# A change to a kernel

A Trainium2 kernel in raw Bass. Each change is traced through the code before it is run; then its result is given, and at the end why.

## The inputs

From the reference program:

~~~python
kernel_name = 'mk_seq_preln_d1_jaxref_r8_fe7940'
_drawn_inputs = setup_inputs
def setup_inputs(seed: int=0):
    np.random.seed(seed)
    _w = jnp.asarray
    def _L0_attn_setup():
        import jax, jax.numpy as jnp
        import numpy as np
        EMBED_DIM = 128
        NUM_HEADS = 16
        HEAD_DIM = EMBED_DIM // NUM_HEADS
        key = jax.random.key(seed)
        k1, k2, k3 = jax.random.split(key, 3)
        inputs = jax.random.normal(k1, (4, 256, EMBED_DIM), dtype=jnp.float32)
        rotation_params = jax.random.normal(k2, (NUM_HEADS, HEAD_DIM), dtype=jnp.float32)
        entangle_params = jax.random.normal(k3, (NUM_HEADS, HEAD_DIM), dtype=jnp.float32)
        return {'inputs': inputs, 'rotation_params': rotation_params, 'entangle_params': entangle_params}
    _L0_attn_in = _L0_attn_setup()
    def _L0_ffn_setup():
        import jax, jax.numpy as jnp
        import numpy as np
        def _bitlinear(x, w_latent):
            scale = jax.lax.stop_gradient(jnp.clip(jnp.mean(jnp.abs(w_latent), axis=1, keepdims=True), 1e-05, None))
            tern = jnp.clip(jnp.round(w_latent / scale), -1.0, 1.0)
            w = w_latent + jax.lax.stop_gradient(tern - w_latent)
            return x @ (w * scale).T
        key = jax.random.key(seed)
        ks = jax.random.split(key, 6)
        dim, hidden, rank = (128, 512, 16)
        B, S = (4, 512)
        x = jax.random.normal(ks[0], (B, S, dim), dtype=jnp.float32)
        w_fc = 0.02 * jax.random.normal(ks[1], (hidden, dim), dtype=jnp.float32)
        w_proj = 0.02 * jax.random.normal(ks[2], (dim, hidden), dtype=jnp.float32)
        u = 0.02 * jax.random.normal(ks[3], (hidden, rank), dtype=jnp.float32)
        v = 0.02 * jax.random.normal(ks[4], (rank, dim), dtype=jnp.float32)
        fast_b = jax.random.normal(ks[5], (rank, rank), dtype=jnp.float32)
        gate = jnp.float32(0.05)
        return {'x': x, 'fast_b': fast_b, 'w_fc': w_fc, 'w_proj': w_proj, 'u': u, 'v': v, 'gate': gate}
    _L0_ffn_in = _L0_ffn_setup()
    _d = {'L0_attn_inputs': _L0_attn_in['inputs'], 'L0_attn_rotation_params': _L0_attn_in['rotation_params'], 'L0_attn_entangle_params': _L0_attn_in['entangle_params'], 'L0_ffn_fast_b': _L0_ffn_in['fast_b'], 'L0_ffn_w_fc': _L0_ffn_in['w_fc'], 'L0_ffn_w_proj': _L0_ffn_in['w_proj'], 'L0_ffn_u': _L0_ffn_in['u'], 'L0_ffn_v': _L0_ffn_in['v'], 'L0_ffn_gate': _L0_ffn_in['gate']}
    _x0 = _d['L0_attn_inputs']
    _d['L0_attn_inputs'] = jax.random.normal(jax.random.fold_in(jax.random.key(seed), 1), (4, 1024, 128), dtype=_x0.dtype)
    del _x0
    return _d
def setup_inputs(seed=0):
    import zlib
    import numpy as np
    out = dict(_drawn_inputs(seed))
    spreads = {}
    factors = {'L0_ffn_fast_b': 8.0,
     'L0_ffn_w_fc': 5.756,
     'L0_ffn_w_proj': 4.62,
     'L0_ffn_u': 8.0,
     'L0_ffn_v': 8.0}
    for name, (base, spread) in spreads.items():
        noise = np.random.default_rng([zlib.crc32(name.encode()), seed]).standard_normal(out[name].shape)
        drawn = base * np.exp(spread * noise) if base else spread * noise
        out[name] = jnp.asarray(drawn.astype(out[name].dtype))
    for name, factor in factors.items():
        out[name] = (out[name] * factor).astype(out[name].dtype)
    return out
~~~

## The kernel

This version passes the check below.

~~~python
from contextlib import ExitStack
import concourse.bass as bass
from concourse import mybir
F32, BF16, I32 = mybir.dt.float32, mybir.dt.bfloat16, mybir.dt.int32
ACT = mybir.ActivationFunctionType
ALU = mybir.AluOpType
AX_X = mybir.AxisListType.X
B, T, C, H = 4, 1024, 128, 16
D = C // H
P = 128
TILES = T // P
HG = 4
GROUPS = B * H // HG
STEPS = GROUPS // 2
HALF = 512
PARTS = 6
ROWS = 6 * D
SROWS = ROWS + 3
VW = 32
HID, RANK = 512, 16
HC = HID // P
FT = 2
EPS = 1e-5
SHIFT_LIMIT = 40.0
MAGIC = float(0x5F3759DF)
WARM_UP = 24
SPLIT_TILES = 6
ST = SPLIT_TILES * P
BOUNDS = 1 + B * H
TAIL = TILES // 2
LAG = 4
def build(nc, x_in, rot, ent, fast_b, w_fc, w_proj, u_in, v_in, gate, out):
    q_dram = nc.dram_tensor("q_scratch", (C, 6, B * T), BF16, kind="Internal").ap()
    k_dram = nc.dram_tensor("k_scratch", (C, 6, B * T), BF16, kind="Internal").ap()
    shift_dram = nc.dram_tensor("shift_scratch", (B * H, 3, T), BF16, kind="Internal").ap()
    with ExitStack() as ctx:
        def sb(name, shape, dt=F32):
            return ctx.enter_context(nc.sbuf_tensor(name, shape, dt))
        def sem(name):
            return ctx.enter_context(nc.semaphore(name))
        psum = ctx.enter_context(nc.psum_tensor("psum", [P, 4096], F32))
        score_ps = [psum[:, 0:1024], psum[:, 1024:2048]]
        o_ps = psum[:, 2048:3072]
        aux_ps = psum[:, 3072:4096]
        X = sb("X", [P, B * TILES, C])
        XN = sb("XN", [P, B * TILES, C])
        staged = sb("staged", [P, SPLIT_TILES, C])
        split = sb("split", [P, PARTS, T], BF16)
        wx, rest_k, rest_q = (sb(n, [P, T]) for n in ("wx", "rest_k", "rest_q"))
        later = sb("later_split", [P, PARTS, ST], BF16)
        later_wx, later_k, later_q = (sb(n, [P, ST]) for n in ("later_wx", "later_rest_k", "later_rest_q"))
        bounds = sb("bounds", [P, BOUNDS])
        by_tile = sb("bounds_by_tile", [P, TILES, H])
        shift_rows = sb("shift_rows", [BOUNDS, 3, T], BF16)
        QT = [sb(f"QT{k}", [P, 2, T], BF16) for k in range(2)]
        KT = [sb(f"KT{k}", [P, 2, T], BF16) for k in range(2)]
        V = [sb(f"V{k}", [P, TILES, HG, VW]) for k in range(2)]
        E = sb("E", [P, 2, HG, T])
        o_sb = sb("o_sb", [P, T])
        att = sb("att", [P, TILES, HG, D])
        rden = sb("rden", [P, TILES, HG])
        bn = sb("bn", [P, B * TILES, 6])
        mv = sb("mv", [P, B * TILES, 2])
        var = sb("var", [P, B * TILES])
        rstd = sb("rstd", [P, B * TILES])
        nt = sb("nt", [P, B * TILES])
        nmr = sb("neg_mean_over_deviation", [P, B * TILES])
        fbn, fmv = sb("fbn", [P, FT, 6]), sb("fmv", [P, FT, 2])
        fvar, frstd, fnt = sb("fvar", [P, FT]), sb("frstd", [P, FT]), sb("fnt", [P, FT])
        fn = sb("fn", [P, FT, C])
        fT = sb("fT", [P, FT * P])
        relu = sb("relu", [P, HC, FT * P])
        relu2 = sb("relu2", [P, HC, FT * P])
        y = [sb(f"y{k}", [P, FT, C]) for k in range(2)]
        ident = sb("ident", [P, P])
        rot_c, ent_c, w_c = (sb(n, [P, 1]) for n in ("rot_c", "ent_c", "w_c"))
        rot_r, ent_r, w_r, wabs = (sb(n, [P, C]) for n in ("rot_r", "ent_r", "w_r", "w_abs"))
        credit = sb("credit", [P, 16])
        bmax = sb("bmax", [BOUNDS, 1])
        bneg = sb("bneg", [BOUNDS, 1])
        flag = sb("flag", [1, 1], I32)
        zrow = sb("zrow", [BOUNDS, T], BF16)
        weights = sb("weights", [P, 2, HID])
        wfc = weights[:, 0, :].rearrange("p (c n) -> p c n", c=HC)
        wpj = weights[:, 1, :]
        staged_w = sb("staged_weights", [P, HID])
        weights_T = sb("weights_T", [P, 2, HID])
        W1 = weights_T[:, 0, :]
        W2 = weights_T[:, 1, :].rearrange("p (c n) -> p c n", c=HC)
        wa, wb = sb("wa", [P, 512]), sb("wb", [P, 512])
        ws, wh = sb("ws", [P, HC]), sb("wh", [P, HC])
        wnh = sb("wnh", [P, HC])
        u_sb = sb("u_sb", [P, HC, RANK])
        v_sb = sb("v_sb", [RANK, C])
        fb_sb = sb("fb_sb", [RANK, RANK])
        fbT = sb("fbT", [RANK, RANK])
        fbv = sb("fbv", [RANK, C])
        uT = sb("uT", [RANK, HID])
        gate_c = sb("gate_c", [RANK, 1])
        low_rank = sb("low_rank", [P, HID])
        rmax = sb("rmax", [P, HG, TILES])
        nmax = sb("nmax", [HG * TILES, P])
        nres = sb("nres", [HG * TILES, P])
        nparts = sb("nparts", [HG * TILES, 3, P], BF16)
        s_x = [sem(f"s_x{b}") for b in range(B)]
        s_w = sem("s_weights_loaded")
        s_lw = sem("s_low_rank_weights_loaded")
        s_wc = sem("s_rot_ent_loaded")
        s_const = sem("s_constants")
        s_preset = sem("s_operands_preset")
        s_norm = sem("s_normed")
        s_xt = sem("s_x_transposed")
        s_split = sem("s_act_split")
        s_rest_k = sem("s_rest_k")
        s_rest_q = sem("s_rest_q")
        s_klow = sem("s_k_low_part")
        s_qlow = sem("s_q_low_part")
        s_parts = sem("s_parts_stored")
        s_stat = sem("s_statistics")
        s_sq = sem("s_squares")
        s_wsq = sem("s_weighted_squares")
        s_bt = sem("s_bounds_by_token")
        s_btt = sem("s_bounds_transposed")
        s_shr = sem("s_shift_rows")
        s_shift = sem("s_shift_stored")
        s_flag = sem("s_flag")
        s_lt = sem("s_low_rank_product")
        s_lr = sem("s_low_rank_copied")
        later_sems = [[sem(f"{m}_later_{n}") for n in ("staged", "transposed", "read", "split", "stored")]
                      for m in "sm"]
        s_qk = [sem(f"s_qk{k}") for k in range(2)]
        s_v = [sem(f"s_v{k}") for k in range(2)]
        s_S = sem("s_scores")
        s_E = sem("s_exps")
        s_pv = sem("s_pv")
        s_ev = sem("s_o_evacuated")
        s_to = sem("s_o_transposed")
        s_att = sem("s_attention_read")
        s_tail = sem("s_tail_products")
        s_tail_n = sem("s_tail_normed")
        s_tail_c = sem("s_tail_copied")
        s_tail_r = sem("s_tail_relu")
        s_tail_r2 = [sem(f"s_tail_relu2_{n}") for n in ("vector", "gpsimd")]
        s_tail_out = [sem(f"s_tail_out_stored{f}") for f in range(2)]
        s_wabs = sem("s_w_abs")
        s_tail_y = sem("s_tail_y")
        s_fTc = sem("s_ffn_transposed_copied")
        s_fn = sem("s_ffn_normed")
        s_fT = sem("s_ffn_transposed")
        s_fc = sem("s_ffn_hidden")
        s_relu = sem("s_ffn_relu")
        s_relu2 = sem("s_ffn_relu2")
        s_fp = sem("s_ffn_projected")
        s_y = sem("s_y")
        s_out = [sem(f"s_out_stored{k}") for k in range(2)]
        s_ws = sem("s_weights_staged")
        s_wt = sem("s_weights_transposed")
        s_wd = sem("s_weights_copied")
        c_pre, c_split, c_general, c_first, c_mid, c_weights, c_last, c_tail = (
            sem(f"c_{n}") for n in ("pre", "split", "general", "first", "mid", "weights", "last", "tail"))
        m_load = sem("m_operands_loaded")
        m_S = sem("m_scores")
        m_max = sem("m_max")
        m_t = sem("m_max_transposed")
        m_parts = sem("m_max_parts")
        m_store = sem("m_shift_stored")
        def load_parts(sp, group, k, done):
            for r in range(2):
                for dst, src in ((QT[k], q_dram), (KT[k], k_dram)):
                    heads = src.rearrange("(x r d) t n -> r x d t n", r=2, d=D)[r]
                    sp.dma_start(dst[64 * r:64 * r + ROWS, :, :],
                                 heads[bass.ds(2 * (group % 4), 2), :, :, bass.ds(T * (group // 4), T)]
                                 .rearrange("x d t n -> (d t) x n")).then_inc(done, 16)
        def load_shifts(sp, group, k, done):
            for r in range(2):
                rows = 64 * r + ROWS
                sp.dma_start(QT[k][rows:rows + 3, :, :],
                             shift_dram.rearrange("(x r) p n -> r p x n", r=2)[r, :, bass.ds(2 * group, 2), :]).then_inc(done, 16)
        PARTS_LOADED = 4 * 16
        LOADED = 6 * 16
        def out_rows(chunk):
            return out.rearrange("b t c -> (b t) c")[bass.ds(chunk * (FT * P), FT * P), :].rearrange("(t p) c -> p t c", p=P)
        def store_parts(sp, parts, tokens, done):
            q, x, n = parts[:, 0:3, :], parts[:, 3:6, :], parts.shape[2]
            sp.dma_start(k_dram[:, 0:3, tokens], x[:, 0:1, :].to_broadcast([P, 3, n])).then_inc(done, 16)
            sp.dma_start(k_dram[:, 3:5, tokens], x[:, 1:2, :].to_broadcast([P, 2, n])).then_inc(done, 16)
            sp.dma_start(k_dram[:, 5:6, tokens], x[:, 2:3, :]).then_inc(done, 16)
            sp.dma_start(q_dram[:, 0:3, tokens], q).then_inc(done, 16)
            sp.dma_start(q_dram[:, 3:5, tokens], q[:, 0:2, :]).then_inc(done, 16)
            sp.dma_start(q_dram[:, 5:6, tokens], q[:, 0:1, :]).then_inc(done, 16)
        def stage_later(pool, i, sems):
            is_staged, transposed = sems[0], sems[1]
            pool.wait_ge(transposed, i + 1)
            nc.gpsimd.tensor_copy(staged[:, :, :], XN[:, bass.ds(TILES + SPLIT_TILES * i, SPLIT_TILES), :]).then_inc(is_staged, 1)
        def transpose_later(pe, i, sems):
            is_staged, transposed = sems[0], sems[1]
            pe.wait_ge(is_staged, i + 1)
            for t in range(SPLIT_TILES):
                last = nc.tensor.transpose(aux_ps[:, P * t:P * (t + 1)], staged[:, t, :], ident[:, :])
            last.then_inc(transposed, 1)
        def split_later(dve, chain, i, sems):
            _, transposed, read, is_split, stored = sems
            x = aux_ps[:, 0:ST]
            dve.wait_ge(stored, 16 * PARTS * i + 16)
            dve.wait_ge(transposed, i + 2)
            chain.then(nc.vector.tensor_copy(later[:, 3, :], x))
            chain.link(nc.vector.tensor_scalar(later_wx[:, :], x, w_c[:, 0:1], None, ALU.mult))
            nc.vector.tensor_tensor(out=later_k[:, :], in0=x, in1=later[:, 3, :], op=ALU.subtract).then_inc(read, 1)
            chain.link(nc.vector.tensor_copy(later[:, 0, :], later_wx[:, :]))
            chain.then(nc.vector.tensor_tensor(out=later_q[:, :], in0=later_wx[:, :], in1=later[:, 0, :], op=ALU.subtract))
            dve.wait_ge(read, i + 2)
            chain.link(nc.vector.tensor_copy(later[:, 4, :], later_k[:, :]))
            chain.then(nc.vector.tensor_copy(later[:, 1, :], later_q[:, :]))
            chain.link(nc.vector.tensor_tensor(out=later[:, 5, :], in0=later_k[:, :], in1=later[:, 4, :], op=ALU.subtract))
            nc.vector.tensor_tensor(out=later[:, 2, :], in0=later_q[:, :], in1=later[:, 1, :],
                                    op=ALU.subtract).then_inc(is_split, 1)
        SPLIT_LINKS = 7
        def store_later(sp, i, sems):
            is_split, stored = sems[3], sems[4]
            sp.wait_ge(is_split, i + 1)
            store_parts(sp, later, bass.ds(T + ST * i, ST), stored)
        main_later, general_later = later_sems
        LATER = (B - 1) * TILES // SPLIT_TILES
        assert LATER == LAG
        block = ctx.enter_context(nc.Block())
        def squares(b):
            return E[:, 0, b, :].rearrange("p (t c) -> p t c", c=C)
        def weighted(b):
            return E[:, 1, b, :].rearrange("p (t c) -> p t c", c=C)
        tail_r = E[:, 0, :, :].rearrange("p h (u n) -> p (h u) n", n=HALF)
        tail_r2 = E[:, 1, :, :].rearrange("p h (u n) -> p (h u) n", n=HALF)
        tail_fn = XN[:, 0:TILES, :]
        tail_y = XN[:, TILES:2 * TILES, :]
        tail_fT = o_sb[:, :].rearrange("p (f n) -> p f n", f=2)
        def tail_t(f):
            return aux_ps[:, HALF * f:HALF * (f + 1)]
        def tail_h(f, c):
            return psum[:, 2048 * f + HALF * c:2048 * f + HALF * (c + 1)]
        def square_tail(engine, ops, n):
            engine.wait_ge(s_tail_r, n + 1)
            ops.tensor_tensor(out=tail_r2[:, n, :], in0=tail_r[:, n, :], in1=tail_r[:, n, :],
                              op=ALU.mult).then_inc(s_tail_r2[n % 2], 1)
        @block.sync
        def _(sp):
            for b in range(B):
                sp.dma_start(X[:, TILES * b:TILES * (b + 1), :],
                             x_in[b].rearrange("(t p) c -> p t c", p=P)).then_inc(s_x[b], 16)
                if b == 0:
                    sp.dma_start(rot_c[:, :], rot.rearrange("h (d o) -> (h d) o", o=1)).then_inc(s_wc, 16)
                    sp.dma_start(ent_c[:, :], ent.rearrange("h (d o) -> (h d) o", o=1)).then_inc(s_wc, 16)
                    for row, src in ((rot_r, rot), (ent_r, ent)):
                        sp.dma_start(row[:, :], src.rearrange("(a h) d -> a (h d)", a=1).to_broadcast([P, C])).then_inc(s_wc, 16)
                    sp.dma_start(u_sb[:, :, :], u_in.rearrange("(t p) r -> p t r", p=P)).then_inc(s_lw, 16)
                    sp.dma_start(v_sb[:, :], v_in).then_inc(s_lw, 16)
                    sp.dma_start(fb_sb[:, :], fast_b).then_inc(s_lw, 16)
                    sp.dma_start(gate_c[:, :], gate.rearrange("(a b) -> a b", a=1).to_broadcast([RANK, 1])).then_inc(s_lw, 16)
            sp.dma_start(wfc, w_fc.rearrange("(t p) c -> p t c", p=P)).then_inc(s_w, 16)
            sp.dma_start(wpj, w_proj).then_inc(s_w, 16)
            sp.wait_ge(s_split, 4)
            sp.wait_ge(s_klow, 1)
            sp.wait_ge(s_split, 5)
            sp.wait_ge(s_qlow, 1)
            store_parts(sp, split, slice(0, T), s_parts)
            sp.wait_ge(s_parts, 16 * PARTS)
            sp.wait_ge(s_preset, 1)
            for k in range(2):
                load_parts(sp, k, k, s_qk[k])
            sp.wait_ge(s_shr, 1)
            sp.dma_start(shift_dram, shift_rows[1:BOUNDS, :, :]).then_inc(s_shift, 16)
            sp.wait_ge(s_shift, 16)
            sp.wait_ge(s_flag, 1)
            general = sp.value_load(flag[0:1, 0:1], min_val=0, max_val=1)
            with sp.If(general == 1):
                with sp.Fori(0, LATER) as i:
                    store_later(sp, i, general_later)
                sp.wait_ge(general_later[4], 16 * PARTS * LATER + 16)
                with sp.Fori(0, GROUPS) as g:
                    sp.wait_ge(m_store, 16 * HG * g + 64)
                    load_parts(sp, g, 0, m_load)
                    sp.wait_ge(m_parts, g + 1)
                    for h in range(HG):
                        sp.dma_start(
                            shift_dram[bass.ds(HG * g + h, 1), :, :].rearrange("h p (t n) -> (h t) p n", n=P),
                            nparts[TILES * h:TILES * (h + 1), :, :]).then_inc(m_store, 16)
                sp.wait_ge(m_store, 16 * HG * GROUPS + 64)
                load_parts(sp, 0, 0, m_load)
            for k in range(2):
                load_shifts(sp, k, k, s_qk[k])
            def next_load(s, k):
                sp.wait_ge(s_S, 64 * s + 32 * k - 32)
                load_parts(sp, 2 * s + k, k, s_qk[k])
                load_shifts(sp, 2 * s + k, k, s_qk[k])
            def store(chunk, k):
                sp.wait_ge(s_y, chunk + 1)
                sp.dma_start(out_rows(chunk), y[k][:, :, :]).then_inc(s_out[k], 16)
            with sp.Fori(0, LATER // 2) as s:
                for k in range(2):
                    store_later(sp, 2 * s + k, main_later)
                    sp.wait_ge(main_later[4], 16 * PARTS * (2 * s + k) + 16 * PARTS + 16)
                    next_load(s + 1, k)
            with sp.Fori(3, STEPS) as s:
                for k in range(2):
                    next_load(s, k)
                    store(2 * s + k - 6, k)
            for k in range(2):
                store(2 * STEPS + k - 6, k)
            for f in range(2):
                sp.wait_ge(s_tail_y, f + 1)
                first = (B - 1) * TILES + TAIL * f
                sp.dma_start(out.rearrange("b t c -> (b t) c")[P * first:P * (first + TAIL), :]
                             .rearrange("(t p) c -> p t c", p=P), tail_y[:, TAIL * f:TAIL * (f + 1), :]).then_inc(s_tail_out[f], 16)
            for k in range(2):
                sp.wait_ge(s_out[k], 16 + 16 * (GROUPS - LAG) // 2)
                sp.wait_ge(s_tail_out[k], 16)
        @block.gpsimd
        def _(pool):
            nc.gpsimd.memset(ident[:, :], 0.0).then_inc(s_const, 1)
            pool.wait_ge(s_const, 1)
            nc.gpsimd.affine_select(out=ident[:, :], in_=ident[:, :], compare_op=ALU.not_equal, fill=1.0,
                                    base=0, pattern=[[-1, P]], channel_multiplier=1).then_inc(s_const, 1)
            for k in range(2):
                last = nc.gpsimd.memset(KT[k][:, :, :], 1.0)
            last.then_inc(s_preset, 1)
            nc.gpsimd.memset(zrow[:, :], 0.0)
            nc.gpsimd.memset(shift_rows[:, :, :], 0.0).then_inc(s_preset, 1)
            nc.gpsimd.memset(V[0][:, :, :, :], 0.0)
            nc.gpsimd.memset(V[1][:, :, :, :], 0.0).then_inc(s_v[1], 1)
            pool.wait_ge(s_v[1], 1)
            nc.gpsimd.memset(V[0][:, :, :, D:D + 1], 1.0)
            nc.gpsimd.memset(V[1][:, :, :, D:D + 1], 1.0).then_inc(s_v[1], 1)
            def weight_squares(b):
                pool.wait_ge(s_sq, b + 1)
                if b == 0:
                    pool.wait_ge(s_wabs, 1)
                nc.gpsimd.tensor_tensor(
                    out=weighted(b), in0=squares(b),
                    in1=wabs[:, :].rearrange("p (o c) -> p o c", o=1).to_broadcast([P, TILES, C]),
                    op=ALU.mult).then_inc(s_wsq, 1)
            pool.wait_ge(s_split, 3)
            nc.gpsimd.tensor_tensor(out=rest_q[:, :], in0=wx[:, :], in1=split[:, 0, :],
                                    op=ALU.subtract).then_inc(s_rest_q, 1)
            pool.wait_ge(s_split, 5)
            nc.gpsimd.tensor_tensor(out=split[:, 2, :], in0=rest_q[:, :], in1=split[:, 1, :],
                                    op=ALU.subtract).then_inc(s_qlow, 1)
            for b in range(B):
                weight_squares(b)
            pool.wait_ge(s_flag, 1)
            general = pool.value_load(flag[0:1, 0:1], min_val=0, max_val=1)
            with pool.If(general == 1):
                pool.wait_ge(s_norm, B)
                with pool.Fori(0, LATER) as i:
                    stage_later(pool, i, general_later)
                pool.wait_ge(general_later[1], LATER + 1)
            def values(step, k):
                nc.gpsimd.tensor_copy(
                    V[k][:, :, :, 0:D],
                    XN[:, bass.ds(TILES * (step // 2), TILES), bass.ds(64 * (step % 2) + 32 * k, HG * D)]
                    .rearrange("p t (h d) -> p t h d", d=D)).then_inc(s_v[k], 1)
            def square(chunk):
                pool.wait_ge(s_relu, chunk + 1)
                nc.gpsimd.tensor_tensor(out=relu2[:, :, :], in0=relu[:, :, :], in1=relu[:, :, :],
                                        op=ALU.mult).then_inc(s_relu2, 1)
            pool.wait_ge(s_norm, B)
            values(0, 0)
            values(0, 1)
            with pool.Fori(0, LATER // 2) as s:
                for k in range(2):
                    stage_later(pool, 2 * s + k, main_later)
                    if k == 1:
                        pool.wait_ge(s_wd, s + 1)
                        nc.gpsimd.tensor_copy(staged_w[:, :], weights[:, bass.ds(s, 1), :].rearrange("p o n -> p (o n)")).then_inc(s_ws, 1)
                    pool.wait_ge(s_pv, 32 * s + 16 * k + 16)
                    values(s + 1, k)
            with pool.Fori(2, STEPS - 1) as s:
                for k in range(2):
                    square(2 * s + k - LAG)
                    pool.wait_ge(s_pv, 32 * s + 16 * k + 16)
                    values(s + 1, k)
            for k in range(2):
                square(2 * STEPS - 2 + k - LAG)
            for c in range(1, 2 * HC, 2):
                square_tail(pool, nc.gpsimd, c)
        @block.scalar
        def _(act):
            act.wait_ge(s_lt, 1)
            nc.scalar.copy(fbT[:, :], o_ps[0:RANK, 0:RANK])
            nc.scalar.copy(uT[:, :], o_ps[0:RANK, HALF:2 * HALF]).then_inc(s_lr, 1)
            act.wait_ge(s_lt, 2)
            act.wait_ge(s_lw, 64)
            nc.scalar.activation(fbv[:, :], aux_ps[0:RANK, 0:C], ACT.Copy, scale=gate_c[:, 0:1]).then_inc(s_lr, 1)
            act.wait_ge(s_lt, 3)
            nc.scalar.copy(low_rank[:, :], o_ps[:, 0:HID]).then_inc(s_lr, 1)
            xT = score_ps[0]
            act.wait_ge(s_xt, 1)
            nc.scalar.copy(split[:, 3, :], xT).then_inc(s_split, 1)
            act.wait_ge(s_wabs, 1)
            nc.scalar.activation(wx[:, :], xT, ACT.Copy, scale=w_c[:, 0:1]).then_inc(s_split, 1)
            act.wait_ge(s_split, 2)
            nc.scalar.copy(split[:, 0, :], wx[:, :]).then_inc(s_split, 1)
            act.wait_ge(s_rest_k, 1)
            nc.scalar.copy(split[:, 4, :], rest_k[:, :]).then_inc(s_split, 1)
            act.wait_ge(s_rest_q, 1)
            nc.scalar.copy(split[:, 1, :], rest_q[:, :]).then_inc(s_split, 1)
            nc.scalar.activation(squares(0), XN[:, 0:TILES, :], ACT.Square).then_inc(s_sq, 1)
            act.wait_ge(s_stat, 1)
            for b in range(1, B):
                for t in range(TILES):
                    n = TILES * b + t
                    last = nc.scalar.activation(squares(b)[:, t, :], X[:, n, :], ACT.Square,
                                                bias=nmr[:, n:n + 1], scale=rstd[:, n:n + 1])
                last.then_inc(s_sq, 1)
            act.wait_ge(s_bt, 1)
            with act.Fori(0, GROUPS) as g:
                for n in range(TILES * HG):
                    jt, h = n // HG, n % HG
                    act.wait_ge(s_S, 32 * g + n + 1)
                    nc.scalar.activation(E[:, jt % 2, h, :], score_ps[n % 2], ACT.Exp).then_inc(s_E, 1)
            for f in range(2):
                act.wait_ge(s_tail, f + 1)
                nc.scalar.copy(tail_fT[:, f, :], tail_t(f)).then_inc(s_tail_c, 1)
            for n in range(2 * HC):
                act.wait_ge(s_tail, n + 3)
                nc.scalar.activation(tail_r[:, n, :], tail_h(n // HC, n % HC), ACT.Relu).then_inc(s_tail_r, 1)
        @block.tensor
        def _(pe):
            pe.wait_ge(s_const, 2)
            pe.wait_ge(s_lw, 64)
            nc.tensor.transpose(o_ps[0:RANK, 0:RANK], fb_sb[:, :], ident[0:RANK, 0:RANK])
            for c in range(HC):
                last = nc.tensor.transpose(o_ps[0:RANK, HALF + P * c:HALF + P * (c + 1)], u_sb[:, c, :], ident[:, :])
            last.then_inc(s_lt, 1)
            pe.wait_ge(s_lr, 1)
            nc.tensor.matmul(aux_ps[0:RANK, 0:C], fbT[:, :], v_sb[:, :], start=True, stop=True).then_inc(s_lt, 1)
            pe.wait_ge(s_lr, 2)
            nc.tensor.matmul(o_ps[:, 0:HID], fbv[:, :], uT[:, :], start=True, stop=True).then_inc(s_lt, 1)
            pe.wait_ge(s_norm, 1)
            for t in range(TILES):
                last = nc.tensor.transpose(score_ps[0][:, P * t:P * (t + 1)], XN[:, t, :], ident[:, :])
            last.then_inc(s_xt, 1)
            pe.wait_ge(s_bt, 1)
            nc.tensor.transpose(aux_ps[0:BOUNDS, 0:P], bounds[:, :], ident[:, :]).then_inc(s_btt, 1)
            pe.wait_ge(s_flag, 1)
            general = pe.value_load(flag[0:1, 0:1], min_val=0, max_val=1)
            def score(k, jt, h, ps, left, right, rows):
                r = h % 2
                for half in range(2):
                    last = nc.tensor.matmul(
                        ps[:, HALF * half:HALF * (half + 1)],
                        left[k][64 * r:64 * r + rows, h // 2, P * jt:P * (jt + 1)],
                        right[k][64 * r:64 * r + rows, h // 2, HALF * half:HALF * (half + 1)],
                        start=True, stop=True, tile_position=(64 * r, 0))
                return last
            with pe.If(general == 1):
                with pe.Fori(0, LATER) as i:
                    pe.wait_ge(general_later[2], i + 1)
                    transpose_later(pe, i, general_later)
                with pe.Fori(0, GROUPS) as g:
                    pe.wait_ge(m_load, PARTS_LOADED * (g + 1))
                    for n in range(HG * TILES):
                        h, it = n // TILES, n % TILES
                        pe.wait_ge(m_max, 32 * g + n + 1)
                        score(0, it, h, score_ps[n % 2], QT, KT, ROWS).then_inc(m_S, 1)
                    pe.wait_ge(m_max, 32 * g + 34)
                    nc.tensor.transpose(aux_ps[0:HG * TILES, 0:P], rmax[:, :, :].rearrange("p h t -> p (h t)"),
                                        ident[:, :]).then_inc(m_t, 1)
                pe.wait_ge(m_load, PARTS_LOADED * (GROUPS + 1))
            def unit(k, n):
                score(k, n // HG, n % HG, score_ps[n % 2], KT, QT, SROWS).then_inc(s_S, 1)
            def pv(k, jt, half):
                for h in range(HG):
                    last = nc.tensor.matmul(
                        o_ps[VW * h:VW * (h + 1), HALF * half:HALF * (half + 1)], V[k][:, jt, h, :],
                        E[:, jt % 2, h, HALF * half:HALF * (half + 1)],
                        start=(jt == 0), stop=(jt == TILES - 1), tile_position=(0, VW * h))
                last.then_inc(s_pv, 1)
            def ffn_transpose(chunk):
                pe.wait_ge(s_fn, chunk + 1)
                for t in range(FT):
                    last = nc.tensor.transpose(aux_ps[:, P * t:P * (t + 1)], fn[:, t, :], ident[:, :])
                last.then_inc(s_fT, 1)
            def ffn_hidden(chunk, c):
                if c == 0:
                    pe.wait_ge(s_fTc, chunk + 1)
                last = nc.tensor.matmul(aux_ps[:, FT * P * c:FT * P * (c + 1)], W1[:, P * c:P * (c + 1)],
                                        fT[:, :], start=True, stop=True)
                if c == HC - 1:
                    last.then_inc(s_fc, 1)
            def ffn_project(chunk, t):
                if t == 0:
                    pe.wait_ge(s_relu2, chunk + 1)
                for c in range(HC):
                    last = nc.tensor.matmul(aux_ps[:, P * t:P * (t + 1)], relu2[:, c, P * t:P * (t + 1)],
                                            W2[:, c, :], start=(c == 0), stop=(c == HC - 1))
                if t == FT - 1:
                    last.then_inc(s_fp, 1)
            def group(s, k, ffn, last_group=False):
                g = 2 * s + k
                chunk = g - LAG
                for jt in range(TILES):
                    if jt == 0:
                        pe.wait_ge(s_v[k], s + (1 if k == 0 else 3))
                        pe.wait_ge(s_ev, 2 * g + 2)
                    for half in range(2):
                        n = HG * (jt + 1) + 2 * half
                        pv(k, jt, half)
                        for m in (n + 2, n + 3):
                            if m < 32:
                                pe.wait_ge(s_E, 32 * g + m - 1)
                                unit(k, m)
                            elif not last_group:
                                if m == 32:
                                    pe.wait_ge(s_qk[1 - k], LOADED * (s + 1 + k))
                                pe.wait_ge(s_E, 32 * g + m - 1)
                                unit(1 - k, m - 32)
                            elif half == 1 or m > 32:
                                pe.wait_ge(s_E, 32 * g + 32)
                        if ffn:
                            if (jt, half) == (1, 0):
                                pe.wait_ge(s_att, g + 1)
                                ffn_transpose(chunk)
                            if jt in (2, 3):
                                ffn_hidden(chunk, 2 * (jt - 2) + half)
                            if jt == 5:
                                ffn_project(chunk, half)
                        elif (jt, half) == (1, 0):
                            pe.wait_ge(s_att, g + 1)
                            transpose_later(pe, g, main_later)
                        elif (k, jt, half) == (1, 6, 0):
                            pe.wait_ge(main_later[2], g + 2)
                            pe.wait_ge(s_ws, s + 1)
                            for c in range(HC):
                                last = nc.tensor.transpose(aux_ps[:, P * c:P * (c + 1)], staged_w[:, P * c:P * (c + 1)], ident[:, :])
                            last.then_inc(s_wt, 1)
                if ffn:
                    pe.wait_ge(s_y, chunk + 1)
                elif k == 0:
                    pe.wait_ge(main_later[2], g + 2)
                else:
                    pe.wait_ge(s_wd, s + 2)
                for t in range(TILES):
                    if t % 4 == 0:
                        pe.wait_ge(s_ev, 2 * g + 3 + t // 4)
                    last = nc.tensor.transpose(aux_ps[:, P * t:P * (t + 1)], o_sb[:, P * t:P * (t + 1)], ident[:, :])
                last.then_inc(s_to, 1)
            for n in range(WARM_UP):
                nc.tensor.matmul(o_ps[:, 0:HALF], split[:, 3, 0:P], split[:, 3, 0:HALF], start=True, stop=True)
            pe.wait_ge(s_qk[0], LOADED)
            for n in range(6):
                if n >= 2:
                    for _ in range(2):
                        nc.tensor.matmul(o_ps[:, 0:HALF], split[:, 3, 0:P], split[:, 3, 0:HALF], start=True, stop=True)
                    pe.wait_ge(s_E, n - 1)
                unit(0, n)
            with pe.Fori(0, 2) as s:
                for k in range(2):
                    group(s, k, False)
            with pe.Fori(2, STEPS - 1) as s:
                for k in range(2):
                    group(s, k, True)
            group(STEPS - 1, 0, True)
            group(STEPS - 1, 1, True, last_group=True)
            for f in range(2):
                pe.wait_ge(s_tail_n, f + 1)
                for t in range(TAIL):
                    last = nc.tensor.transpose(tail_t(f)[:, P * t:P * (t + 1)], tail_fn[:, TAIL * f + t, :], ident[:, :])
                last.then_inc(s_tail, 1)
            for f in range(2):
                pe.wait_ge(s_tail_c, 2)
                for c in range(HC):
                    nc.tensor.matmul(tail_h(f, c), W1[:, P * c:P * (c + 1)], tail_fT[:, f, :],
                                     start=True, stop=True).then_inc(s_tail, 1)
            for f in range(2):
                pe.wait_ge(s_tail_r2[0], 2 * f + 2)
                pe.wait_ge(s_tail_r2[1], 2 * f + 2)
                for t in range(TAIL):
                    for c in range(HC):
                        last = nc.tensor.matmul(tail_h(f, 0)[:, P * t:P * (t + 1)], tail_r2[:, HC * f + c, P * t:P * (t + 1)],
                                                W2[:, c, :], start=(c == 0), stop=(c == HC - 1))
                last.then_inc(s_tail, 1)
        class Chain:
            def __init__(self, dve, done, before=0):
                self.dve, self.done, self.before, self.n = dve, done, before, 0
            def then(self, ins):
                ins.then_inc(self.done, 1)
                self.n += 1
            def ready(self):
                self.dve.wait_ge(self.done, self.before + self.n)
            def link(self, ins):
                self.then(ins)
                self.ready()
        def layernorm_rstd(dve, ch, mvs, v, r, t):
            ch.link(nc.vector.tensor_scalar(v, mvs[:, :, 1:2].rearrange("p t o -> p (t o)"), EPS, None, ALU.add))
            ch.link(nc.vector.tensor_scalar(t.bitcast(I32), v.bitcast(I32), 1, None, ALU.logical_shift_right))
            ch.link(nc.vector.tensor_scalar(r.bitcast(I32), t.bitcast(I32), -1.0, MAGIC, ALU.mult, ALU.add))
            for _ in range(3):
                ch.link(nc.vector.scalar_tensor_tensor(out=t, in0=r, scalar=-0.5, in1=r, op0=ALU.mult, op1=ALU.mult))
                ch.link(nc.vector.tensor_tensor(out=t, in0=t, in1=v, op=ALU.mult))
                ch.link(nc.vector.scalar_tensor_tensor(out=r, in0=t, scalar=1.5, in1=r, op0=ALU.add, op1=ALU.mult))
        RSQRT_LINKS = 12
        @block.vector
        def _(dve):
            ch = Chain(dve, c_pre)
            for i, (done, n) in enumerate(((m_max, 2), (m_store, 64), (s_ev, 2), (s_att, 1), (s_out[0], 16), (s_out[1], 16),
                                           (main_later[1], 1), (main_later[2], 1), (main_later[4], 16),
                                           (general_later[1], 1), (general_later[2], 1), (general_later[4], 16))):
                nc.vector.memset(credit[:, i:i + 1], 0.0).then_inc(done, n)
            def statistics(b):
                dve.wait_ge(s_x[b], 16)
                for t in range(TILES * b, TILES * (b + 1)):
                    ch.then(nc.vector.bn_stats(bn[:, t, :], X[:, t, :]))
                ch.ready()
                for t in range(TILES * b, TILES * (b + 1)):
                    ch.then(nc.vector.bn_aggr(mv[:, t, :], bn[:, t, :]))
            def rstds(b0, b1):
                ch.ready()
                tiles = slice(TILES * b0, TILES * b1)
                layernorm_rstd(dve, ch, mv[:, tiles, :], var[:, tiles], rstd[:, tiles], nt[:, tiles])
            def norm(b):
                for t in range(TILES * b, TILES * (b + 1)):
                    last = nc.vector.tensor_scalar(XN[:, t, :], X[:, t, :], mv[:, t, 0:1], rstd[:, t:t + 1],
                                                   ALU.subtract, ALU.mult)
                last.then_inc(s_norm, 1)
            def bound(b):
                dve.wait_ge(s_wsq, b + 1)
                ch.link(nc.vector.tensor_reduce(by_tile[:, :, :], weighted(b).rearrange("p t (h d) -> p t h d", d=D), AX_X, ALU.add))
                ch.link(nc.vector.tensor_reduce(bounds[:, 1 + H * b:1 + H * (b + 1)],
                                                by_tile[:, :, :].rearrange("p t h -> p h t"), AX_X, ALU.max))
            statistics(0)
            rstds(0, 1)
            norm(0)
            dve.wait_ge(s_wc, 64)
            ch.then(nc.vector.scalar_tensor_tensor(out=w_c[:, :], in0=rot_c[:, :], scalar=float(D) ** -0.5,
                                                   in1=ent_c[:, :], op0=ALU.mult, op1=ALU.mult))
            ch.link(nc.vector.scalar_tensor_tensor(out=w_r[:, :], in0=rot_r[:, :], scalar=float(D) ** -0.5,
                                                   in1=ent_r[:, :], op0=ALU.mult, op1=ALU.mult))
            nc.vector.scalar_tensor_tensor(out=wabs[:, :], in0=w_r[:, :], scalar=-1.0, in1=w_r[:, :],
                                           op0=ALU.mult, op1=ALU.max).then_inc(s_wabs, 1)
            statistics(1)
            dve.wait_ge(s_split, 2)
            nc.vector.tensor_tensor(out=rest_k[:, :], in0=score_ps[0], in1=split[:, 3, :], op=ALU.subtract).then_inc(s_rest_k, 1)
            statistics(2)
            dve.wait_ge(s_split, 4)
            nc.vector.tensor_tensor(out=split[:, 5, :], in0=rest_k[:, :], in1=split[:, 4, :], op=ALU.subtract).then_inc(s_klow, 1)
            statistics(3)
            rstds(1, B)
            nc.vector.scalar_tensor_tensor(out=nmr[:, TILES:], in0=mv[:, TILES:, 0:1].rearrange("p t o -> p (t o)"),
                                           scalar=-1.0, in1=rstd[:, TILES:], op0=ALU.mult, op1=ALU.mult).then_inc(s_stat, 1)
            for b in range(B):
                bound(b)
            nc.vector.tensor_reduce(bounds[:, 0:1], bounds[:, 1:BOUNDS], AX_X, ALU.max).then_inc(s_bt, 1)
            dve.wait_ge(s_btt, 1)
            ch.link(nc.vector.tensor_reduce(bmax[:, :], aux_ps[0:BOUNDS, 0:P], AX_X, ALU.max))
            nc.vector.tensor_scalar(flag[:, :], bmax[0:1, :], SHIFT_LIMIT, None, ALU.is_gt).then_inc(s_flag, 1)
            ch.link(nc.vector.tensor_scalar(bneg[:, :], bmax[:, :], -1.01, -1e-3, ALU.mult, ALU.add))
            dve.wait_ge(s_preset, 2)
            nc.vector.tensor_scalar(shift_rows[:, 0, :], zrow[:, :], bneg[:, 0:1], None, ALU.add).then_inc(s_shr, 1)
            dve.wait_ge(s_flag, 1)
            general = dve.value_load(flag[0:1, 0:1], min_val=0, max_val=1)
            for b in range(1, B):
                norm(b)
            with dve.If(general == 1):
                with dve.Fori(0, LATER) as i:
                    chain = Chain(dve, c_split, SPLIT_LINKS * i)
                    split_later(dve, chain, i, general_later)
                    assert chain.n == SPLIT_LINKS
                with dve.Fori(0, GROUPS) as g:
                    for n in range(HG * TILES):
                        dve.wait_ge(m_S, 32 * g + n + 1)
                        nc.vector.tensor_reduce(rmax[:, n // TILES, n % TILES:n % TILES + 1], score_ps[n % 2],
                                                AX_X, ALU.max).then_inc(m_max, 1)
                    gc = Chain(dve, c_general, 5 * g)
                    dve.wait_ge(m_t, g + 1)
                    gc.link(nc.vector.tensor_scalar(nmax[:, :], aux_ps[0:HG * TILES, 0:P], -1.0, None, ALU.mult))
                    gc.link(nc.vector.tensor_copy(nparts[:, 0, :], nmax[:, :]))
                    gc.link(nc.vector.tensor_tensor(out=nres[:, :], in0=nmax[:, :], in1=nparts[:, 0, :], op=ALU.subtract))
                    gc.link(nc.vector.tensor_copy(nparts[:, 1, :], nres[:, :]))
                    gc.link(nc.vector.tensor_tensor(out=nmax[:, :], in0=nres[:, :], in1=nparts[:, 1, :], op=ALU.subtract))
                    nc.vector.tensor_copy(nparts[:, 2, :], nmax[:, :]).then_inc(m_parts, 1)
            wc = Chain(dve, c_weights)
            dve.wait_ge(s_w, 32)
            def ternary(w, rows, width):
                a = wa[:, :].rearrange("p (t c) -> p t c", t=rows)
                m = wb[:, :].rearrange("p (t c) -> p t c", t=rows)
                def wide(x):
                    return x[:, 0:rows].rearrange("p (t o) -> p t o", o=1).to_broadcast([P, rows, width])
                wc.link(nc.vector.tensor_reduce(ws[:, 0:rows], w, AX_X, ALU.add, apply_absolute_value=True))
                wc.link(nc.vector.tensor_scalar(ws[:, 0:rows], ws[:, 0:rows], 1.0 / width, EPS, ALU.mult, ALU.max))
                wc.then(nc.vector.tensor_scalar(wh[:, 0:rows], ws[:, 0:rows], 0.5, None, ALU.mult))
                wc.link(nc.vector.tensor_scalar(wnh[:, 0:rows], ws[:, 0:rows], -0.5, None, ALU.mult))
                wc.then(nc.vector.tensor_tensor(out=a, in0=w, in1=wide(wh), op=ALU.is_gt))
                wc.link(nc.vector.tensor_tensor(out=m, in0=w, in1=wide(wnh), op=ALU.is_lt))
                wc.link(nc.vector.tensor_tensor(out=a, in0=a, in1=m, op=ALU.subtract))
                wc.link(nc.vector.tensor_tensor(out=m, in0=a, in1=w, op=ALU.subtract))
                wc.link(nc.vector.tensor_tensor(out=a, in0=m, in1=w, op=ALU.add))
                wc.link(nc.vector.tensor_tensor(out=w, in0=a, in1=wide(ws), op=ALU.mult))
            ternary(wfc, HC, C)
            ternary(wpj.rearrange("p (t c) -> p t c", t=1), 1, HID)
            nc.vector.memset(wh[:, :], 0.0).then_inc(s_wd, 1)
            def finish_group(chain, s, k):
                g = 2 * s + k
                for half in range(2):
                    dve.wait_ge(s_pv, 16 * g + 15 + half)
                    nc.vector.tensor_copy(o_sb[:, HALF * half:HALF * (half + 1)],
                                          o_ps[:, HALF * half:HALF * (half + 1)]).then_inc(s_ev, 1)
                dve.wait_ge(s_to, g + 1)
                heads = aux_ps.rearrange("p (t h v) -> p t h v", t=TILES, h=HG)
                chain.link(nc.vector.reciprocal(rden[:, :, :], heads[:, :, :, D:D + 1].rearrange("p t h o -> p t (h o)")))
                nc.vector.tensor_tensor(
                    out=att[:, :, :, :].rearrange("p t h d -> p (t h) d"),
                    in0=aux_ps.rearrange("p (th v) -> p th v", v=VW)[:, :, 0:D],
                    in1=rden[:, :, :].rearrange("p t (h o) -> p (t h) o", o=1).to_broadcast([P, TILES * HG, D]),
                    op=ALU.mult).then_inc(s_att, 1)
                dve.wait_ge(s_att, g + 2)
                xs = X[:, bass.ds(TILES * (s // 2), TILES), bass.ds(64 * (s % 2) + 32 * k, HG * D)]
                chain.link(nc.vector.tensor_tensor(out=xs, in0=xs, in1=att[:, :, :, :].rearrange("p t h d -> p t (h d)"),
                                                   op=ALU.add))
            FINISH_LINKS = 2
            def ffn(chain, pair, k):
                chunk = 2 * pair + k
                def tile(t):
                    return X[:, bass.ds(FT * chunk + t, 1), :].rearrange("p t c -> p (t c)")
                for t in range(FT):
                    chain.then(nc.vector.bn_stats(fbn[:, t, :], tile(t)))
                chain.ready()
                chain.then(nc.vector.memset(fnt[:, :], 0.0))
                for t in range(FT):
                    chain.then(nc.vector.bn_aggr(fmv[:, t, :], fbn[:, t, :]))
                chain.ready()
                layernorm_rstd(dve, chain, fmv, fvar[:, :], frstd[:, :], fnt[:, :])
                for t in range(FT):
                    last = nc.vector.tensor_scalar(fn[:, t, :], tile(t), fmv[:, t, 0:1], frstd[:, t:t + 1],
                                                   ALU.subtract, ALU.mult)
                last.then_inc(s_fn, 1)
                dve.wait_ge(s_fT, chunk + 1)
                nc.vector.tensor_copy(fT[:, :], aux_ps[:, 0:FT * P]).then_inc(s_fTc, 1)
                dve.wait_ge(s_fc, chunk + 1)
                nc.vector.tensor_scalar(relu[:, :, :].rearrange("p c n -> p (c n)"), aux_ps, 0.0, None,
                                        ALU.max).then_inc(s_relu, 1)
                dve.wait_ge(s_fp, chunk + 1)
                dve.wait_ge(s_out[k], 16 * pair + 16)
                nc.vector.tensor_tensor(
                    out=y[k][:, :, :], in0=aux_ps[:, 0:FT * P].rearrange("p (t c) -> p t c", c=C),
                    in1=X[:, bass.ds(FT * chunk, FT), :], op=ALU.add).then_inc(s_y, 1)
            FFN_LINKS = 2 * FT + RSQRT_LINKS + 1
            each = SPLIT_LINKS + FINISH_LINKS
            with dve.Fori(0, LATER // 2) as s:
                for k in range(2):
                    chain = Chain(dve, c_first, each * (2 * s + k))
                    split_later(dve, chain, 2 * s + k, main_later)
                    if k == 1:
                        dve.wait_ge(s_wt, s + 1)
                        nc.vector.tensor_copy(weights_T[:, bass.ds(s, 1), :].rearrange("p o n -> p (o n)"),
                                              aux_ps[:, 0:HID]).then_inc(s_wd, 1)
                    finish_group(chain, s, k)
            dve.wait_ge(s_wd, 3)
            dve.wait_ge(s_lr, 3)
            nc.vector.tensor_tensor(out=W1, in0=W1, in1=low_rank[:, :], op=ALU.add)
            each = FINISH_LINKS + FFN_LINKS
            with dve.Fori(2, STEPS - 1) as s:
                for k in range(2):
                    chain = Chain(dve, c_mid, each * (2 * s + k - LAG))
                    ffn(chain, s - LAG // 2, k)
                    finish_group(chain, s, k)
                    assert chain.n == each
            chain = Chain(dve, c_last)
            for k in range(2):
                ffn(chain, STEPS - 1 - LAG // 2, k)
                finish_group(chain, STEPS - 1, k)
            first, tc = (B - 1) * TILES, Chain(dve, c_tail)
            for t in range(TILES):
                tc.then(nc.vector.bn_stats(bn[:, t, :], X[:, first + t, :]))
            tc.ready()
            tc.then(nc.vector.memset(nt[:, 0:TILES], 0.0))
            for t in range(TILES):
                tc.then(nc.vector.bn_aggr(mv[:, t, :], bn[:, t, :]))
            tc.ready()
            layernorm_rstd(dve, tc, mv[:, 0:TILES, :], var[:, 0:TILES], rstd[:, 0:TILES], nt[:, 0:TILES])
            for t in range(TILES):
                last = nc.vector.tensor_scalar(tail_fn[:, t, :], X[:, first + t, :], mv[:, t, 0:1], rstd[:, t:t + 1],
                                               ALU.subtract, ALU.mult)
                if t % TAIL == TAIL - 1:
                    last.then_inc(s_tail_n, 1)
            for n in range(0, 2 * HC, 2):
                square_tail(dve, nc.vector, n)
            for f in range(2):
                dve.wait_ge(s_tail, 3 + 2 * HC + f)
                nc.vector.tensor_tensor(
                    out=tail_y[:, TAIL * f:TAIL * (f + 1), :], in0=tail_h(f, 0).rearrange("p (t c) -> p t c", c=C),
                    in1=X[:, first + TAIL * f:first + TAIL * (f + 1), :], op=ALU.add).then_inc(s_tail_y, 1)
_INS = ["L0_attn_inputs", "L0_attn_rotation_params", "L0_attn_entangle_params", "L0_ffn_fast_b",
        "L0_ffn_w_fc", "L0_ffn_w_proj", "L0_ffn_u", "L0_ffn_v", "L0_ffn_gate"]
def kernel(**inputs):
    import numpy as _np
    import concourse.bacc as _bacc
    from concourse import mybir as _mybir
    from concourse.bass_utils import run_bass_kernel_spmd as _run
    nc = _bacc.Bacc("TRN2", target_bir_lowering=False, num_devices=1)
    arrays, args = {}, []
    for name in _INS:
        a = _np.ascontiguousarray(inputs[name])
        a = a.reshape(1) if a.ndim == 0 else a
        arrays[f"in_{name}_dram"] = a
        args.append(nc.dram_tensor(f"in_{name}_dram", a.shape, _mybir.dt.from_np(a.dtype), kind="ExternalInput").ap())
    args.append(nc.dram_tensor("out_0_dram", (B, T, C), _mybir.dt.float32, kind="ExternalOutput").ap())
    build(nc, *args)
    r = _run(nc, [arrays], core_ids=[0])
    return r.results[0]["out_0_dram"]
~~~

## The check

Each version is built for the chip and then run in the instruction-level simulator with its race detector on. The run must end, and the outputs must be finite and agree with the reference within bounds. A version can fail by a data race, a semaphore race, a deadlock, NaN or inf, wrong values, a read of memory that it has not written, or a refusal by the build. The simulator fills memory that was never written with NaN and refuses most reads of bytes that still belong to an earlier tile. The race detector takes semaphore waits and drains, with what follows from them, as order. Queue order serves between TensorE's matmuls and transposes, except in the row-tile case below; on another engine it does not order a compute instruction's write after an earlier compute instruction's read, whatever the distance. It also counts as data races, when nothing orders them, two engines on one PSUM bank and 32-partition quadrant, reads included; two matmuls from different row tiles of one tiling mode into one bank and quadrant; and two Pool instructions in which different Q7 cores both read or both write the same 16 partitions, the cores being counted from each operand's start partition. A wait on an engine's compute instruction covers its earlier compute instructions. Most reads of SBUF or PSUM bytes last written under another tensor's name are refused, padding included.

## Change 1, to the kernel above

~~~diff
--- before.py
+++ after.py
@@ -12,6 +12,7 @@
 HG = 4
 GROUPS = B * H // HG
 STEPS = GROUPS // 2
+QUARTER = 256
 HALF = 512
 PARTS = 6
 ROWS = 6 * D
@@ -28,6 +29,7 @@
 ST = SPLIT_TILES * P
 BOUNDS = 1 + B * H
 TAIL = TILES // 2
+AHEAD = 5
 LAG = 4
 def build(nc, x_in, rot, ent, fast_b, w_fc, w_proj, u_in, v_in, gate, out):
     q_dram = nc.dram_tensor("q_scratch", (C, 6, B * T), BF16, kind="Internal").ap()
@@ -466,13 +468,15 @@
                 pe.wait_ge(m_load, PARTS_LOADED * (GROUPS + 1))
             def unit(k, n):
                 score(k, n // HG, n % HG, score_ps[n % 2], KT, QT, SROWS).then_inc(s_S, 1)
-            def pv(k, jt, half):
+            def pv(k, jt, quarter):
+                cols = slice(QUARTER * quarter, QUARTER * (quarter + 1))
                 for h in range(HG):
                     last = nc.tensor.matmul(
-                        o_ps[VW * h:VW * (h + 1), HALF * half:HALF * (half + 1)], V[k][:, jt, h, :],
-                        E[:, jt % 2, h, HALF * half:HALF * (half + 1)],
-                        start=(jt == 0), stop=(jt == TILES - 1), tile_position=(0, VW * h))
-                last.then_inc(s_pv, 1)
+                        o_ps[VW * h:VW * (h + 1), cols], V[k][:, jt, h, :], E[:, jt % 2, h, cols],
+                        start=(jt == 0 and quarter % 2 == 0),
+                        stop=(jt == TILES - 1 and quarter % 2 == 1), tile_position=(0, VW * h))
+                if quarter % 2 == 1:
+                    last.then_inc(s_pv, 1)
             def ffn_transpose(chunk):
                 pe.wait_ge(s_fn, chunk + 1)
                 for t in range(FT):
@@ -502,8 +506,10 @@
                         pe.wait_ge(s_ev, 2 * g + 2)
                     for half in range(2):
                         n = HG * (jt + 1) + 2 * half
-                        pv(k, jt, half)
-                        for m in (n + 2, n + 3):
+                        for m in (n + 1, n + 2):
+                            if half == 0 and m == n + 1:
+                                pe.wait_ge(s_E, 32 * g + n)
+                            pv(k, jt, m - HG * (jt + 1) - 1)
                             if m < 32:
                                 pe.wait_ge(s_E, 32 * g + m - 1)
                                 unit(k, m)
@@ -512,8 +518,6 @@
                                     pe.wait_ge(s_qk[1 - k], LOADED * (s + 1 + k))
                                 pe.wait_ge(s_E, 32 * g + m - 1)
                                 unit(1 - k, m - 32)
-                            elif half == 1 or m > 32:
-                                pe.wait_ge(s_E, 32 * g + 32)
                         if ffn:
                             if (jt, half) == (1, 0):
                                 pe.wait_ge(s_att, g + 1)
@@ -545,7 +549,7 @@
             for n in range(WARM_UP):
                 nc.tensor.matmul(o_ps[:, 0:HALF], split[:, 3, 0:P], split[:, 3, 0:HALF], start=True, stop=True)
             pe.wait_ge(s_qk[0], LOADED)
-            for n in range(6):
+            for n in range(AHEAD):
                 if n >= 2:
                     for _ in range(2):
                         nc.tensor.matmul(o_ps[:, 0:HALF], split[:, 3, 0:P], split[:, 3, 0:HALF], start=True, stop=True)
~~~

### Trace

1. The hunks, in order.
 - `QUARTER = 256` and `AHEAD = 5` are added.
 - `pv` takes a quarter of 256 columns of `o_ps` (banks 4 and 5). `start` is set on quarters 0 and 2 at jt 0, and `stop` on quarters 1 and 3 at jt 7. `s_pv` is incremented on odd quarters only.
 - In `group`, units m run over (n+1, n+2) instead of (n+2, n+3), with one `pv` quarter before each. A wait `s_E >= 32g+n` opens each jt.
 - The last-group wait `s_E >= 32g+32` is removed.
 - The lead-in issues units 0..4 instead of 0..5.

2. Indices. `m - HG*(jt+1) - 1` at jt 0: half 0 has n=4 and m=5,6, giving quarters 0,1; half 1 has n=6 and m=7,8, giving 2,3. At jt 3: n=16 gives m=17,18 and n=18 gives m=19,20, again 0..3. At jt 7: m=33,34,35,36, again 0..3. The four slices cover 0..1024 of both `o_ps` and `E`.

3. Is each unit issued exactly once? The lead-in issues 0..4. Group 0 issues 5..8 at jt 0, up to 29..32 at jt 6 and 33..36 at jt 7. Unit 32 is the next group's unit 0 and 36 its unit 4, so the next group also begins with five ahead and starts at m=5. The last group issues 5..31 and skips m>=32. `s_S` still ends each group's units at 32(g+1), which is what `act.wait_ge(s_S, 32 * g + n + 1)` and `next_load` count on.

4. Does `pv` read finished exponentials? At jt it reads `E[:, jt%2, h, cols]` for h 0..3, produced by exps 4jt..4jt+3. Formerly unit 5's wait (`s_E >= 4`) covered jt 0; now unit 4 waits only for `s_E >= 3`. The new wait under `half == 0 and m == n + 1` asks for 32g+4 at jt 0, 32g+8 at jt 1 and 32g+32 at jt 7, exactly the exps needed. It precedes quarter 0, and quarters 1..3 follow on the same queue.

5. Can an exp overwrite an `E` slot still being read? Exp 8 (jt 2, slot 0) waits for unit 8's `s_S`. Unit 8 is m=8 at jt 0, issued after `pv(k,0,3)`. The Trainium skill's TensorE page states that matmuls start and complete in program order, so unit 8's increment covers all four quarters. In general the first exp to reuse the slot of jt is unit 4jt+8, the last m of that jt. Across groups: unit 32 follows `pv(k,6,3)` and unit 36 follows `pv(k,7,3)`; these are the next group's first writes to slots 0 and 1. Ordered in each case.

6. Score banks. Unit m reuses `score_ps[m%2]` after exp m-2, needing `s_E >= 32g+m-1`. Unit 5 waits for 4, unit 8 for 7, unit 33 for 32g+32. Parity survives m-32, and h%2 equals n%2, so each bank keeps a single row tile, 0 or 64.

7. Accumulation over quarters. Do quarters 0 and 1, sharing bank 4, clobber each other? At jt 0, quarter 0 has `start=True` and clears the written bits of bank 4 in quadrant h, then writes columns 0..255. Quarter 1 has `start=False`. The Trainium skill's PSUM page says a matmul without the first flag overwrites where the bit is clear, and that the clear covers the whole 2 KiB bank over the written quadrants. Columns 256..511 are therefore overwritten at jt 0, whatever the warm-up matmuls or the previous group left there. At jt 1..7 both quarters add. Quarters 2 and 3 do likewise in bank 5. Only units into banks 0..3 come between, and each h has its own 32-partition quadrant, so no other clear reaches these bits. Had quarter 1 also carried `start`, it would have cleared quarter 0's bits; `quarter % 2 == 0` excludes that.

8. `s_pv` counts. There are two per jt, hence 16 per group as before. The vector engine waits for `16g+15`, which is jt 7 quarter 1, before copying bank 4. Quarters 2 and 3 then write only bank 5, so no bank conflict arises. `16g+16` is quarter 3, before the bank 5 copy. Pool's `32*s + 16*k + 16` before `values` also means all reads of `V[k]` are complete. The next group's writes to `o_ps` stay behind `s_ev >= 2g+2`.

9. Does the new order create a cycle? At the opening of jt, units through 4jt+4 have been issued, so `s_E >= 4jt+4` needs only units 0..4jt+3, and ACT needs only `s_S` for those. `s_qk[1-k]` is awaited at m=32, still jt 6 half 1; that load needs `s_S >= 32g`, the units of group g-1, all issued. The FFN and weight branches keep their positions, and their waits concern `aux_ps` consumers. No cycle.

10. The removed wait in the last group. Units m>=32 are skipped there, yet the jt 7 opening wait asks for `32g+32`, the same value. The tail's writes to score banks come after it on the same queue, so all exps have read those banks. Tail writes to `o_ps` follow the `s_ev` waits of the final transposes. ACT's writes into `tail_r` wait for `s_tail`, which follows every `pv`.

11. Legality. Each matmul moves 256 fp32 columns within one bank, with K=128 and M=32 at column tile 32h. Dtypes and partitions are unchanged. `QUARTER` and `AHEAD` are module constants defined before use. No memory is added.

12. Weighing. No fault emerged from the trace. The riskiest change is quarter 1 accumulating without its own `start`, closed by `start=(jt == 0 and quarter % 2 == 0)` clearing the shared bank first. The next riskiest is the shortened lead, closed by `pe.wait_ge(s_E, 32 * g + n)`. The version is expected to pass.

Verdict before the run: it passes the check (chance of passing: 92 in 100).

### Result

The version passed the check.

## Why change 1 passed

A near version failed with a data race:

~~~text
RaceCondition: Single-core race (core 0)
WRITE(E) without proper synchronization with prior op READ(E) which is PE instruction #79, but this WRITE is only synchronized with PE instructions through #78.
Prior Instruction I-1228 :  PE Matmult out=[dt.float32@psum_set+2816:[[4096, 32], [1, 256]]] in=[dt.float32@E_set+768:[[8192, 128], [1, 256]], dt.float32@V0_set:[[1024, 128], [1, 32]]] start_tensor_calc=False stop_tensor_calc=False tile_size=(128, 32) tile_position=(0, 0) 
[cut]
~~~

From that version to this one:

~~~diff
--- before.py
+++ after.py
@@ -30,4 +30,5 @@
 BOUNDS = 1 + B * H
 TAIL = TILES // 2
+AHEAD = 5
 LAG = 4
 def build(nc, x_in, rot, ent, fast_b, w_fc, w_proj, u_in, v_in, gate, out):
@@ -506,6 +507,8 @@
                     for half in range(2):
                         n = HG * (jt + 1) + 2 * half
-                        for m in (n + 2, n + 3):
-                            pv(k, jt, m - HG * (jt + 1) - 2)
+                        for m in (n + 1, n + 2):
+                            if half == 0 and m == n + 1:
+                                pe.wait_ge(s_E, 32 * g + n)
+                            pv(k, jt, m - HG * (jt + 1) - 1)
                             if m < 32:
                                 pe.wait_ge(s_E, 32 * g + m - 1)
@@ -516,6 +519,4 @@
                                 pe.wait_ge(s_E, 32 * g + m - 1)
                                 unit(1 - k, m - 32)
-                            elif half == 1 or m > 32:
-                                pe.wait_ge(s_E, 32 * g + 32)
                         if ffn:
                             if (jt, half) == (1, 0):
@@ -549,5 +550,5 @@
                 nc.tensor.matmul(o_ps[:, 0:HALF], split[:, 3, 0:P], split[:, 3, 0:HALF], start=True, stop=True)
             pe.wait_ge(s_qk[0], LOADED)
-            for n in range(6):
+            for n in range(AHEAD):
                 if n >= 2:
                     for _ in range(2):
~~~

The tight spot is the reuse of an `E` slot. Unit 8's `s_S` increment lets ACT run exp 8, which overwrites slot 0, head 0, all 1024 columns, while jt 0's products read that slot. In this version jt 0 issues units 5..8 and each follows its quarter: `pv(k, jt, m - HG * (jt + 1) - 1)` gives quarter 3 at m=8, just before unit 8. By the Trainium skill's TensorE page, matmuls complete in program order, so unit 8's increment covers quarter 3. The checker likewise lets a wait on an engine's compute instruction cover its earlier compute instructions.

The near version kept six units ahead and looped `for m in (n + 2, n + 3)`, so m=8 paired with quarter 2 and quarter 3 came after unit 8. Its message fits: the read at `E_set+768`, 256 wide, with `V0_set` at offset 0 and output at `psum_set+2816` is quarter 3 of jt 0, head 0. "only synchronized with PE instructions through #78" stops just short of it. The write is likely exp 8; the message does not name it.

With one unit less ahead, unit 4's wait gives only `s_E >= 3`. The added `pe.wait_ge(s_E, 32 * g + n)` restores the four exps that jt 0 reads.

On a chip. No chip run of this version is shown, and a pass in the simulator leaves that open.

The trace in hindsight. The forecast was right. Step 5 decided it: unit 4jt+8 is the last m of its jt and follows quarter 3, the order whose absence raced in the near version. Step 4 closed the shortened lead.

Step 7 is false in "Only units into banks 0..3 come between": `ffn_transpose`, `ffn_hidden`, `ffn_project`, `transpose_later` and the weight transposes write `aux_ps`, banks 6 and 7, between the quarters; banks 4 and 5 remain untouched, so its conclusion holds. Step 9 is false in "their waits concern `aux_ps` consumers": `s_fn`, `s_relu2` and `s_ws` wait for producers of operands.

Step 12 ranked the shared `start` as riskiest, while the near run broke on the `E` slot. The pass settles the accumulation and deadlock doubts for the checker only.

To carry over. When a read of a double-buffered slot is split into pieces interleaved with the instructions whose increments release that slot, check that the last piece precedes the releasing increment. If the lead is shortened to get that order, recount which wait still covers the slot's writers.
